# Half-by-half keeping of raw score blocks in the single-kind edge attention: split waits on the tensor engine and a new order on the scalar engine

A Trainium2 kernel in raw Bass, reviewed for correctness before it was run.

## The reference

~~~python
import numpy as np
import jax
import jax.numpy as jnp
def _softmax(x, axis=-1):
    return jax.nn.softmax(x, axis=axis)
def _gelu(x):
    return jax.nn.gelu(x, approximate=True)
def _silu(x):
    return jax.nn.silu(x)
def _sigmoid(x):
    return jax.nn.sigmoid(x)
def _layernorm(x, axis=-1, eps=1e-05):
    m = jnp.mean(x, axis=axis, keepdims=True)
    v = jnp.var(x, axis=axis, keepdims=True)
    return (x - m) / jnp.sqrt(v + eps)
def _scatter_add(tgt, idx, src, axis=0):
    return tgt.at[idx].add(src)
def _segment_sum(src, seg, n):
    return jax.ops.segment_sum(src, seg, n)
kernel_name = 'mk_adj_ffn_d2_adj_r2_478934'
def setup_inputs(seed: int=0):
    np.random.seed(seed)
    _w = jnp.asarray
    def _rec_inputs():
        import jax
        import jax.numpy as jnp
        _gk = jax.random.key(seed)
        x = -0.0002928 + 1 * jax.random.normal(jax.random.fold_in(_gk, 1), (8, 1024, 128), jnp.float32)
        _a = jax.random.bernoulli(jax.random.fold_in(_gk, 2), 0.0078125, (8, 1024, 1024))
        _a = jnp.logical_or(_a, jnp.swapaxes(_a, -1, -2))
        _a = jnp.logical_or(_a, jnp.eye(1024, dtype=bool))
        adj = _a.astype(jnp.int32)
        return (x, adj)
    x, adj = _rec_inputs()
    def _L0_gnn_setup():
        import jax, jax.numpy as jnp
        import numpy as np
        ALPHA = 0.2
        NEG_BIG = -9000000000000000.0
        key = jax.random.key(seed)
        k1, k2, k3, k4 = jax.random.split(key, 4)
        bs, N, Fin, Fout = (4, 2048, 128, 128)
        inp = jax.random.normal(k1, (bs, N, Fin), dtype=jnp.float32)
        adj = jax.random.randint(k2, (bs, N, N), 0, 2, dtype=jnp.int32)
        W = jax.random.normal(k3, (Fin, Fout), dtype=jnp.float32) * (1.414 / np.sqrt(Fin))
        a = jax.random.normal(k4, (2 * Fout, 1), dtype=jnp.float32) * 0.1
        return {'input': inp, 'adj': adj, 'W': W, 'a': a}
    _L0_gnn_all = _L0_gnn_setup()
    _L0_gnn_in = {k: v for k, v in _L0_gnn_all.items() if k in ('W', 'a')}
    del _L0_gnn_all
    def _L0_ffn_setup():
        import jax, jax.numpy as jnp
        import numpy as np
        E = 8
        K = 2
        D = 128
        H = 256
        DOUT = 128
        EPS = 1e-05
        key = jax.random.key(seed)
        ks = jax.random.split(key, 9)
        s = 0.02
        return {'x': jax.random.normal(ks[0], (4, 4096, D), jnp.float32), 'gamma': 1.0 + 0.05 * jax.random.normal(ks[1], (D,), jnp.float32), 'beta': 0.05 * jax.random.normal(ks[2], (D,), jnp.float32), 'Wr': 0.01 * jax.random.normal(ks[3], (D, E), jnp.float32), 'br': jnp.zeros((E,), jnp.float32), 'W1': s * jax.random.normal(ks[4], (E, D, H), jnp.float32), 'b1': s * jax.random.normal(ks[5], (E, H), jnp.float32), 'W2': s * jax.random.normal(ks[6], (E, H, DOUT), jnp.float32), 'b2': s * jax.random.normal(ks[7], (E, DOUT), jnp.float32)}
    _L0_ffn_all = _L0_ffn_setup()
    _L0_ffn_in = {k: v for k, v in _L0_ffn_all.items() if k in ('gamma', 'beta', 'Wr', 'br', 'W1', 'b1', 'W2', 'b2')}
    del _L0_ffn_all
    def _L1_gnn_setup():
        import jax, jax.numpy as jnp
        import numpy as np
        NEG_INF = -9000000000000000.0
        LEAKY_SLOPE = 0.2
        key = jax.random.key(seed)
        k1, k2, k3, k4, k5, k6 = jax.random.split(key, 6)
        B, N, D = (256, 200, 128)
        hidden = jax.random.normal(k1, (B, N, D), dtype=jnp.float32)
        adj = jax.random.randint(k2, (B, N, N), 0, 5, dtype=jnp.int32)
        a0 = jax.random.normal(k3, (D,), dtype=jnp.float32)
        a1 = jax.random.normal(k4, (D,), dtype=jnp.float32)
        a2 = jax.random.normal(k5, (D,), dtype=jnp.float32)
        a3 = jax.random.normal(k6, (D,), dtype=jnp.float32)
        return {'hidden': hidden, 'adj': adj, 'a0': a0, 'a1': a1, 'a2': a2, 'a3': a3}
    _L1_gnn_all = _L1_gnn_setup()
    _L1_gnn_in = {k: v for k, v in _L1_gnn_all.items() if k in ('a0', 'a1', 'a2', 'a3')}
    del _L1_gnn_all
    def _L1_ffn_setup():
        import jax, jax.numpy as jnp
        import numpy as np
        BN_EPS = 0.001
        def _bn(h, g, b, m, v):
            return g * (h - m) * jax.lax.rsqrt(v + BN_EPS) + b
        key = jax.random.key(seed)
        ks = jax.random.split(key, 8)
        B, F, Df = (128, 64, 128)
        E, H, D = (8, 128, 128)
        s1 = 1.0 / np.sqrt(Df)
        s2 = 1.0 / np.sqrt(H)
        return {'x': jax.random.normal(ks[0], (B, F, Df), jnp.float32), 'Wr': jax.random.normal(ks[1], (Df, E), jnp.float32) * s1, 'br': jnp.zeros((E,), jnp.float32), 'W1': jax.random.normal(ks[2], (E, Df, H), jnp.float32) * s1, 'b1': jnp.zeros((E, H), jnp.float32), 'g1': jnp.ones((E, H), jnp.float32), 'be1': jnp.zeros((E, H), jnp.float32), 'm1': jnp.zeros((E, H), jnp.float32), 'v1': jnp.ones((E, H), jnp.float32), 'W2': jax.random.normal(ks[3], (E, H, H), jnp.float32) * s2, 'b2': jnp.zeros((E, H), jnp.float32), 'g2': jnp.ones((E, H), jnp.float32), 'be2': jnp.zeros((E, H), jnp.float32), 'm2': jnp.zeros((E, H), jnp.float32), 'v2': jnp.ones((E, H), jnp.float32), 'Wo': jax.random.normal(ks[4], (E, H, D), jnp.float32) * s2, 'bo': jnp.zeros((E, D), jnp.float32)}
    _L1_ffn_all = _L1_ffn_setup()
    _L1_ffn_in = {k: v for k, v in _L1_ffn_all.items() if k in ('Wr', 'br', 'W1', 'b1', 'g1', 'be1', 'm1', 'v1', 'W2', 'b2', 'g2', 'be2', 'm2', 'v2', 'Wo', 'bo')}
    del _L1_ffn_all
    return {'x': x, 'adj': adj, 'L0_gnn_W': _L0_gnn_in['W'], 'L0_gnn_a': _L0_gnn_in['a'], 'L0_ffn_gamma': _L0_ffn_in['gamma'], 'L0_ffn_beta': _L0_ffn_in['beta'], 'L0_ffn_Wr': _L0_ffn_in['Wr'], 'L0_ffn_br': _L0_ffn_in['br'], 'L0_ffn_W1': _L0_ffn_in['W1'], 'L0_ffn_b1': _L0_ffn_in['b1'], 'L0_ffn_W2': _L0_ffn_in['W2'], 'L0_ffn_b2': _L0_ffn_in['b2'], 'L1_gnn_a0': _L1_gnn_in['a0'], 'L1_gnn_a1': _L1_gnn_in['a1'], 'L1_gnn_a2': _L1_gnn_in['a2'], 'L1_gnn_a3': _L1_gnn_in['a3'], 'L1_ffn_Wr': _L1_ffn_in['Wr'], 'L1_ffn_br': _L1_ffn_in['br'], 'L1_ffn_W1': _L1_ffn_in['W1'], 'L1_ffn_b1': _L1_ffn_in['b1'], 'L1_ffn_g1': _L1_ffn_in['g1'], 'L1_ffn_be1': _L1_ffn_in['be1'], 'L1_ffn_m1': _L1_ffn_in['m1'], 'L1_ffn_v1': _L1_ffn_in['v1'], 'L1_ffn_W2': _L1_ffn_in['W2'], 'L1_ffn_b2': _L1_ffn_in['b2'], 'L1_ffn_g2': _L1_ffn_in['g2'], 'L1_ffn_be2': _L1_ffn_in['be2'], 'L1_ffn_m2': _L1_ffn_in['m2'], 'L1_ffn_v2': _L1_ffn_in['v2'], 'L1_ffn_Wo': _L1_ffn_in['Wo'], 'L1_ffn_bo': _L1_ffn_in['bo']}
def reference(x, adj, L0_gnn_W, L0_gnn_a, L0_ffn_gamma, L0_ffn_beta, L0_ffn_Wr, L0_ffn_br, L0_ffn_W1, L0_ffn_b1, L0_ffn_W2, L0_ffn_b2, L1_gnn_a0, L1_gnn_a1, L1_gnn_a2, L1_gnn_a3, L1_ffn_Wr, L1_ffn_br, L1_ffn_W1, L1_ffn_b1, L1_ffn_g1, L1_ffn_be1, L1_ffn_m1, L1_ffn_v1, L1_ffn_W2, L1_ffn_b2, L1_ffn_g2, L1_ffn_be2, L1_ffn_m2, L1_ffn_v2, L1_ffn_Wo, L1_ffn_bo):
    import jax
    import jax.numpy as jnp
    def _L0_gnn_ref(input, adj, W, a):
        import jax, jax.numpy as jnp
        import numpy as np
        ALPHA = 0.2
        NEG_BIG = -9000000000000000.0
        h = jnp.matmul(input, W)
        Fout = W.shape[1]
        a1 = a[:Fout, 0]
        a2 = a[Fout:, 0]
        f1 = jnp.einsum('bnf,f->bn', h, a1)
        f2 = jnp.einsum('bnf,f->bn', h, a2)
        e = jax.nn.leaky_relu(f1[:, :, None] + f2[:, None, :], negative_slope=ALPHA)
        logits = jnp.where(adj > 0, e, NEG_BIG)
        attention = jax.nn.softmax(logits, axis=1)
        h_prime = jnp.matmul(attention, h)
        return jax.nn.elu(h_prime)
    def _L0_ffn_ref(x, gamma, beta, Wr, br, W1, b1, W2, b2):
        import jax, jax.numpy as jnp
        import numpy as np
        E = 8
        K = 2
        D = 128
        H = 256
        DOUT = 128
        EPS = 1e-05
        mu = jnp.mean(x, axis=-1, keepdims=True)
        var = jnp.mean(jnp.square(x - mu), axis=-1, keepdims=True)
        xn = (x - mu) * jax.lax.rsqrt(var + EPS) * gamma + beta
        logits = jnp.einsum('bsd,de->bse', xn, Wr) + br
        top_vals, top_idx = jax.lax.top_k(logits, K)
        w = jax.nn.softmax(top_vals, axis=-1)
        w_full = jnp.einsum('bsk,bske->bse', w, jax.nn.one_hot(top_idx, E, dtype=w.dtype))
        y = jnp.zeros(x.shape[:-1] + (DOUT,), x.dtype)
        for e in range(E):
            h = jax.nn.gelu(jnp.einsum('bsd,dh->bsh', xn, W1[e]) + b1[e], approximate=False)
            y_e = jnp.einsum('bsh,hd->bsd', h, W2[e]) + b2[e]
            y = y + y_e * w_full[..., e, None]
        return y
    def _L1_gnn_ref(hidden, adj, a0, a1, a2, a3):
        import jax, jax.numpy as jnp
        import numpy as np
        NEG_INF = -9000000000000000.0
        LEAKY_SLOPE = 0.2
        def edge_score(a):
            s = jnp.einsum('bid,bjd->bij', hidden * a, hidden)
            return jax.nn.leaky_relu(s, LEAKY_SLOPE)
        e0, e1, e2, e3 = (edge_score(a0), edge_score(a1), edge_score(a2), edge_score(a3))
        alpha = jnp.where(adj == 1, e0, NEG_INF)
        alpha = jnp.where(adj == 2, e1, alpha)
        alpha = jnp.where(adj == 3, e2, alpha)
        alpha = jnp.where(adj == 4, e3, alpha)
        alpha = jax.nn.softmax(alpha, axis=-1)
        return jnp.matmul(alpha, hidden)
    def _L1_ffn_ref(x, Wr, br, W1, b1, g1, be1, m1, v1, W2, b2, g2, be2, m2, v2, Wo, bo):
        import jax, jax.numpy as jnp
        import numpy as np
        BN_EPS = 0.001
        def _bn(h, g, b, m, v):
            return g * (h - m) * jax.lax.rsqrt(v + BN_EPS) + b
        feat = jnp.mean(x, axis=0)
        w = jax.nn.softmax(feat @ Wr + br, axis=-1)
        h = jnp.einsum('bfd,edh->bfeh', x, W1) + b1
        h = jax.nn.relu(_bn(h, g1, be1, m1, v1))
        h = jnp.einsum('bfeh,ehk->bfek', h, W2) + b2
        h = jax.nn.relu(_bn(h, g2, be2, m2, v2))
        y = jnp.einsum('bfeh,ehd->bfed', h, Wo) + bo
        return jnp.einsum('bfed,fe->bfd', y, w)
    x = x + _L0_gnn_ref(_layernorm(x, axis=-1), adj, L0_gnn_W, L0_gnn_a)
    x = x + _L0_ffn_ref(_layernorm(x, axis=-1), L0_ffn_gamma, L0_ffn_beta, L0_ffn_Wr, L0_ffn_br, L0_ffn_W1, L0_ffn_b1, L0_ffn_W2, L0_ffn_b2)
    x = x + _L1_gnn_ref(_layernorm(x, axis=-1), adj, L1_gnn_a0, L1_gnn_a1, L1_gnn_a2, L1_gnn_a3)
    x = x + _L1_ffn_ref(_layernorm(x, axis=-1), L1_ffn_Wr, L1_ffn_br, L1_ffn_W1, L1_ffn_b1, L1_ffn_g1, L1_ffn_be1, L1_ffn_m1, L1_ffn_v1, L1_ffn_W2, L1_ffn_b2, L1_ffn_g2, L1_ffn_be2, L1_ffn_m2, L1_ffn_v2, L1_ffn_Wo, L1_ffn_bo)
    return x
_drawn_inputs = setup_inputs
def setup_inputs(seed=0):
    import zlib
    import numpy as np
    out = dict(_drawn_inputs(seed))
    spreads = {'L0_ffn_br': (0.0, 0.1),
     'L1_ffn_br': (0.0, 0.8),
     'L1_ffn_b1': (0.0, 0.675),
     'L1_ffn_g1': (1.0, 0.6),
     'L1_ffn_be1': (0.0, 0.731),
     'L1_ffn_m1': (0.0, 0.676),
     'L1_ffn_v1': (1.0, 0.6),
     'L1_ffn_b2': (0.0, 0.484),
     'L1_ffn_g2': (1.0, 0.6),
     'L1_ffn_be2': (0.0, 0.528),
     'L1_ffn_m2': (0.0, 0.503),
     'L1_ffn_v2': (1.0, 0.6),
     'L1_ffn_bo': (0.0, 0.356)}
    factors = {'L0_ffn_gamma': 6.413, 'L0_ffn_beta': 6.795, 'L0_ffn_b1': 8.0}
    for name, (base, spread) in spreads.items():
        noise = np.random.default_rng([zlib.crc32(name.encode()), seed]).standard_normal(out[name].shape)
        drawn = base * np.exp(spread * noise) if base else spread * noise
        out[name] = jnp.asarray(drawn.astype(out[name].dtype))
    for name, factor in factors.items():
        out[name] = (out[name] * factor).astype(out[name].dtype)
    return out
~~~

## The kernel before

This version passed the check below.

Parts that the change does not touch are left out, as marked.

~~~python
from contextlib import ExitStack
from itertools import accumulate
import concourse.bass as bass
from concourse import mybir
F32 = mybir.dt.float32
BF16 = mybir.dt.bfloat16
I32 = mybir.dt.int32
ALU = mybir.AluOpType
ACT = mybir.ActivationFunctionType
AX_X = mybir.AxisListType.X
P = 128
HALF = 512
SLOPE = 0.2
BLOCKED = -float(2 ** 55)
EPS = 1e-5
BN_EPS = 1e-3
class Count:
    def __init__(self):
        self.base, self.n = 0, 0
    def next(self):
        self.n += 1
        return self.base + self.n
# ... lines 23 to 30 left out
def wait(eng, sem, value):
    if not isinstance(value, int) or value > 0:
        eng.wait_ge(sem, value)
def reached(n, k):
    return not isinstance(n, int) or n >= k
def program(nc, x, adj, p, out):
    B, N, D = x.shape
    NT = N // P
    E = p["L0_ffn_W1"].shape[0]
    HID = p["L0_ffn_W1"].shape[2]
    HC = HID // P
    assert D == P and N == 2 * HALF and HID == 2 * P and E * HID == 2 * N and E * P == N and N == NT * P
    with ExitStack() as whole:
        sems = []
        def sem(name):
            sems.append(name)
            return whole.enter_context(nc.semaphore(name))
        def sb(name, shape, dt=F32, ctx=whole):
            return ctx.enter_context(nc.sbuf_tensor(name, shape, dt))
        X = sb("X", [P, B * N])
# ... lines 51 to 59 left out
        WIDE = P + 2 + E
# ... lines 61 to 83 left out
        XTN = sb("XTN", [P, B * N])
# ... lines 85 to 87 left out
        kept_masks = nc.dram_tensor("masks", [B, P, NT * N], BF16).ap()
# ... lines 89 to 181 left out
        CHOSEN, SHARE, ROW = (sb(n, [P, B * 2 * NT]) for n in ("CHOSEN", "SHARE", "ROW"))
        ROW_I = sb("ROW_I", [P, B * 2 * NT], I32)
        NB = 2 * B * N // HALF + E - 1
        FROM, TO, EXPERT, NEED = (sb(n, [1, NB], I32) for n in ("FROM", "TO", "EXPERT", "NEED"))
        EACH = 16 * 2 * NT
        AT_I = [sb(f"AT_I{q}", [P, 2 * NT], I32) for q in range(2)]
        shift8, TMP = sb("shift8", [P, E]), sb("TMP", [P, B * 2 * NT])
        BLOCK = HALF
        SEATS = B * N + BLOCK
        SPARE = E * SEATS
        sorted_x = nc.dram_tensor("sorted_x", [E * SEATS + BLOCK, P], F32).ap()
        sorted_y = nc.dram_tensor("sorted_y", [NB * BLOCK, P], F32).ap()
# ... lines 194 to 196 left out
        SENT_LOW, SENT_ALL = (B // 2 - 1) * EACH, B // 2 * EACH
        FT = sb("FT", [P, N])
# ... lines 199 to 204 left out
        EARLY, RING = 12, 8
        TAKEN, TO_READY, UNTIL_READY = 5, 10, 11
        with ExitStack() as ctx:
            def tile(name, shape, dt=F32):
                return sb(name, shape, dt, ctx)
            ADJ = XTN[:, :].bitcast(I32).rearrange("p (t n) -> p t n", t=NT)
            HELD = NT * N // 2
            NMW = tile("NMW", [P, 2 * HELD])
            NM = NMW[:, :].bitcast(BF16).rearrange("p (q t n) -> p q t n", q=2, t=NT)
            seen = tile("seen", [P, 2, 2, N], BF16)
            one_row = tile("one_row", [P, HALF], BF16)
            ST, MV = tile("ST", [P, NT, 6]), tile("MV", [P, NT, 2])
            SPREAD, LESS_R, SPREAD_R, ROOT_R = (tile(n, [P, 2, NT]) for n in ("SPREAD", "LESS_R", "SPREAD_R", "ROOT_R"))
            ROOT = tile("ROOT", [P, 3, NT])
            XNT = tile("XNT", [P, N])
            H = tile("H", [P, 2, NT, WIDE])
            F2 = tile("F2", [P, 2, NT])
            F3 = tile("F3", [P, 3, NT], BF16)
            FR = tile("FR", [P, NT])
            F1R = tile("F1R", [P, 2, P], BF16)
            R4, Y = tile("R4", [P, 2, N]), tile("Y", [P, 4, N])
            NMX, Z, RZ = (tile(n, [P, 4]) for n in ("NMX", "Z", "RZ"))
            HS = tile("HS", [P, 3, P])
            EL, XR = Vo, [V1, V2]
            XG = tile("XG", [P, 3, NT, E])
            LG, Q, OH1, OH2, L2, SEAT = (tile(n, [P, NT, E]) for n in ("LG", "Q", "OH1", "OH2", "L2", "SEAT"))
            m1, m2, dd, ex, s1 = (tile(n, [P, NT]) for n in ("m1", "m2", "dd", "ex", "s1"))
            CH = tile("CH", [P, NT + 1, E], BF16)
            NEXT = tile("NEXT", [P, E])
# ... lines 234 to 247 left out
            T = [ctx.enter_context(nc.psum_tensor(f"T{i}", [P, N], F32)) for i in range(2)]
            O = ctx.enter_context(nc.psum_tensor("O", [P, N], F32))
            M = [ctx.enter_context(nc.psum_tensor(f"M{i}", [P, HALF], F32)) for i in range(2)]
# ... lines 251 to 267 left out
            LAST, G, STATS, PCOL = B - 1, B * NT, 1, 4
            RK_AT = 3 * WIDE
# ... lines 270 to 278 left out
            XB = part("XB").rearrange("p (k t d) -> p k t d", k=3, t=4)
# ... lines 280 to 282 left out
            YB = NMW[:, HELD:2 * HELD].rearrange("p (k t d) -> p k t d", k=RING, t=4)
            GE = R4[:, :, :].rearrange("p q (c n) -> p q c n", c=HC)
            bN, bU, bY = ([t[:, h * HALF:(h + 1) * HALF] for h in range(2)] for t in (T[0], T[1], O))
            XP = [m[:, :] for m in M]
# ... lines 287 to 291 left out
            JOIN, NORM, TURN, LATE, ROWS_STEP = 27, 33, 35, 17, 2 * E + 1
            OTHERS, ROWS_FROM = RING + 1, RING + 1
            assert HC == 2 and NB == 39 and NT == 8 and ROWS_FROM + E < 18 and EARLY + 16 - 4 <= 24 < JOIN and RING + E // 2 == EARLY == RING + 4
            block = ctx.enter_context(nc.Block(no_gpsimd_drain=True))
            THIRD = [(0, 3), (3, 6), (6, 8)]
            MH = [M[0], M[1], M[0]]
# ... lines 298 to 535 left out
            def _(pe):
                def turn_x(b, h):
                    pe.wait_ge(x_loaded[b % 4], 16 * (b // 4 + 1))
                    if h == 0:
                        if b >= 1:
                            pe.wait_ge(h_ready[2], b)
                        if b >= 3 and not late_rank(b - 1):
                            pe.wait_ge(rk_read, b - 2)
                    elif b >= 1:
# ... lines 545 to 587 left out
                def rank(b):
# ... lines 589 to 592 left out
                    RK = ranks_of(b)
# ... lines 594 to 672 left out
                TB, TC, PL = M[0][:, 0:1 + E], M[1][:, 0:5 * NB + 2], M[1][:, HALF // 2:HALF // 2 + P]
# ... lines 674 to 753 left out
            def _(act):
                def copy_xnt(b, h):
                    act.wait_ge(xnt_ps[h], b + 1)
                    if b >= 1:
                        act.wait_ge(h_ps[2], b)
                    nc.scalar.copy(XNT[:, h * HALF:(h + 1) * HALF], M[h][:, :]).then_inc(xnt_ready[h], 1)
                def copy_h(b, k):
                    act.wait_ge(h_ps[k], b + 1)
# ... lines 762 to 764 left out
                    first, end = THIRD[k]
                    nc.scalar.copy(H[:, b % 2, first:end, :].rearrange("p t d -> p (t d)"), MH[k][:, 0:(end - first) * WIDE]
                                   ).then_inc(h_ready[k], 1)
                def relu(g):
# ... lines 769 to 804 left out
                def first_weights(k):
# ... lines 806 to 812 left out
                    expert[k] = act.value_load(EXPERT[0:1, k:k + 1], min_val=0, max_val=E - 1)
                    nc.scalar.copy(B1E[:, k % 2, :], pcol[:, bass.ds(expert[k] * HC + at["L0_ffn_b1"], HC)])
                    nc.scalar.copy(W1E[:, k % 2, :], W1[:, bass.ds(expert[k] * HID, HID)]).then_inc(w1_ready, 1)
                def second_weights(k):
                    if k >= 2:
                        act.wait_ge(out_ready, k - 1)
                    nc.scalar.copy(W2E[:, k % 2, :], W2[:, bass.ds(expert[k] * HC * P, HC * P)]).then_inc(w2_ready, 1)
                for h in range(2):
                    copy_xnt(0, h)
# ... lines 822 to 869 left out
                def copy_x0(h):
                    act.wait_ge(x0_done, X0_TURNED)
                    nc.scalar.copy(x0t[:, h * HALF:(h + 1) * HALF], XP[h][:, :]).then_inc(x0_done, 1)
                prob(G - 1)
                copy_bx(0)
# ... lines 875 to 893 left out
            def _(dve):
# ... lines 895 to 956 left out
                def shift(g):
# ... lines 958 to 960 left out
                    v.tensor_tensor_reduce(Y[:, g % 4, :], T[g % 2][:, :], R4[:, g % 2, :], -SLOPE, 3.0e38, ALU.add,
                                           ALU.min, NMX[:, g % 4:g % 4 + 1]).then_inc(y_ready, 1)
                def share(g):
                    b, c = g // NT, g % NT
# ... lines 965 to 970 left out
                def elu(b):
                    for h in range(2):
                        dve.wait_ge(ex_ready, 2 * b + h + 1)
                        el = EL[:, h * HALF:(h + 1) * HALF]
                        v.scalar_tensor_tensor(out=el, in0=el, scalar=1.0, in1=O[:, h * HALF:(h + 1) * HALF], op0=ALU.min,
                                               op1=ALU.max).then_inc(el_ready, 1)
                def add(b):
# ... lines 978 to 1004 left out
                def seat(b):
                    q = b % 2
                    dve.wait_ge(rk_ps, b + 1)
                    RK = ranks_of(b)
# ... lines 1009 to 1055 left out
                TB, TC, PL = M[0][:, 0:1 + E], M[1][:, 0:5 * NB + 2], M[1][:, HALF // 2:HALF // 2 + P]
# ... lines 1057 to 1289 left out
        def either(name):
            if name not in shared_sems:
                shared_sems[name] = sem("c_" + name)
            return shared_sems[name]
        def edge_attention(kinds, ctx, pre):
            def tile(name, shape, dt=F32):
                return sb(pre + name, shape, dt, ctx)
            ADJ = tile("ADJ", [P, 4, N], I32)
            NK = tile("NK", [P, 2, kinds, N], BF16)
            AK = tile("AK", [P, 2, kinds, P])
            ST, MV, RS = tile("ST", [P, NT, 6]), tile("MV", [P, NT, 2]), tile("RS", [P, 2, NT])
            MVN, RSN = tile("MVN", [P, NT, 2]), tile("RSN", [P, 2, NT])
            YG = W1[:, :].rearrange("p (k d) -> p k d", d=P)
            ROW_B = tile("ROW_B", [P, 2 * NT], I32)
            XN = tile("XN", [P, N])
            XNN = b20
            XB, XT = W2, tile("XT", [P, 2 * N])
            ACC = tile("ACC", [P, 2, N]) if kinds > 1 else None
            R4, Y, PR, PT = (tile(n, [P, 2, N]) for n in ("R4", "Y", "PR", "PT"))
            MX, NMX, Z, RZ = (tile(n, [P, 2]) for n in ("MX", "NMX", "Z", "RZ"))
            T = [ctx.enter_context(nc.psum_tensor(f"{pre}T{i}", [P, N], F32)) for i in range(2)]
            TP = [ctx.enter_context(nc.psum_tensor(f"{pre}TP{i}", [P, HALF], F32)) for i in range(2)]
            O = ctx.enter_context(nc.psum_tensor(pre + "O", [P, HALF], F32))
            M = ctx.enter_context(nc.psum_tensor(pre + "M", [P, HALF], F32))
# ... lines 1314 to 1323 left out
            K = kinds
            LAST = B - 1
# ... lines 1326 to 1380 left out
            def _(pe):
# ... lines 1382 to 1430 left out
                def batch(b, first, last):
                    for r in range(NT):
                        scores(b, r)
                        if not last and r == 6:
                            turn_x(b + 1, 0, first)
                        if r >= 1:
                            turn_p(b, r - 1)
                        elif not first:
                            turn_p(b - 1, NT - 1)
                        if r >= 2:
                            attend(b, r - 2)
                        elif not first:
                            attend(b - 1, NT - 2 + r)
                        if not first and r in (4, 5):
                            turn_next(b - 1, r - 4, 2 * b + 2)
                        if not last and r == 6:
                            turn_x(b + 1, 1)
                for h in range(2):
# ... lines 1449 to 1457 left out
            def _(act):
                def copy_xt(b, h):
                    act.wait_ge(xt_ps, 2 * b + h + 1)
                    wait(act, t_ready, (b - 1) * NT * K)
                    wait(act, made, (b - 1) * NT)
                    nc.scalar.copy(XT[:, bass.ds((b % 2) * N + h * HALF, HALF)], M[:, :]).then_inc(xt_ready, 1)
                def copy_next(b, h):
                    act.wait_ge(nt_ps, 2 * b + h + 1)
                    nc.scalar.copy(XTN[:, bass.ds(b * N + h * HALF, HALF)], M[:, :]).then_inc(nt_ready, 1)
                def relu(b, r):
                    g = b * NT + r
                    wait(act, y_ready, g - 1)
                    if K > 1:
                        act.wait_ge(t_ready, g * K + 1)
                        nc.scalar.copy(ACC[:, r % 2, :], T[0][:, :]).then_inc(t_read, 1)
                        act.wait_ge(acc_ready, g * (K - 1) + K - 1)
                        nc.scalar.activation(R4[:, r % 2, :], ACC[:, r % 2, :], ACT.Relu, scale=4.0).then_inc(r4_ready, 1)
# ... lines 1475 to 1484 left out
                def copy_p(b, r):
                    g = b * NT + r
                    act.wait_ge(tp_ps[0], g + 1)
                    wait(act, pv_done, g - 1)
                    nc.scalar.copy(PT[:, r % 2, 0:HALF], TP[0][:, :]).then_inc(tp_read[0], 1)
                def batch(b, first, last):
                    for r in range(NT):
                        relu(b, r)
                        if not last and r == 6:
                            copy_xt(b + 1, 0)
                        if r >= 1:
                            copy_p(b, r - 1)
                        elif not first:
                            copy_p(b - 1, NT - 1)
                        prob(b, r)
                        if not first and r in (4, 5):
                            copy_next(b - 1, r - 4)
                        if not last and r == 6:
                            copy_xt(b + 1, 1)
                for h in range(2):
# ... lines 1505 to 1511 left out
            def _(dve):
# ... lines 1513 to 1576 left out
                def batch(b, first, last):
                    for r in range(NT):
                        if not (last and r == NT - 1):
                            make(b + (r + 1) // NT, (r + 1) % NT)
                        shift(b, r)
                        if r >= 1:
                            copy_p(b, r - 1)
                        elif not first:
                            copy_p(b - 1, NT - 1)
                        if r >= 2:
                            add(b, r - 2)
                        elif not first:
                            add(b - 1, NT - 2 + r)
                        if not first:
                            if r == 1:
                                stats_next(b - 1)
                            if r == 3:
                                norm_next(b - 1)
                        if not last:
                            for k in range(2):
                                if r == ((2, 3) if first else (0, 2))[k]:
# ... lines 1598 to 1605 left out
                batch(0, True, False)
                with dve.Fori(1, LAST) as b:
                    step.loop(b - 1, 10)
                    batch(b, False, False)
                step.end(LAST - 1)
                batch(LAST, False, True)
                copy_p(LAST, NT - 1)
                add(LAST, NT - 2)
                add(LAST, NT - 1)
        def one_kind(ctx):
            def tile(name, shape, dt=F32):
                return sb("f_" + name, shape, dt, ctx)
            RING = 4
            MK = tile("MK", [P, RING, N], BF16)
            XN, XT, XTA = tile("XN", [P, 2, N]), tile("XT", [P, 2, N]), tile("XTA", [P, 2, N])
            R4, Y, PT = tile("R4", [P, 2, N]), tile("Y", [P, 3, N]), tile("PT", [P, 2, N])
            LOW, Z, RZ = tile("LOW", [P, RING]), tile("Z", [P, RING]), tile("RZ", [P, RING])
            ST, MV, RS = tile("ST", [P, NT, 6]), tile("MV", [P, NT, 2]), tile("RS", [P, 2, NT])
            STN, MVN, RSN = tile("STN", [P, NT, 6]), tile("MVN", [P, 2, NT, 2]), tile("RSN", [P, 2, NT])
            YG = [w[:, :].rearrange("p (k d) -> p k d", d=P) for w in (W1, W2)]
            XNN = b20
            RAW = tile("RAW", [P, NT * (NT - 1) // 2 * P])
            T = [ctx.enter_context(nc.psum_tensor(f"f_T{i}", [P, N], F32)) for i in range(2)]
            TP = [ctx.enter_context(nc.psum_tensor(f"f_TP{i}", [P, HALF], F32)) for i in range(2)]
            O = ctx.enter_context(nc.psum_tensor("f_O", [P, HALF], F32))
            M = ctx.enter_context(nc.psum_tensor("f_M", [P, HALF], F32))
            def xn(b):
                return FT[:, :] if b == 0 else XN[:, b % 2, :]
            def xt(b):
                return x0t if b == 0 else XT[:, b % 2, :]
            def xta(b):
                return x0ta if b == 0 else XTA[:, b % 2, :]
            def mask(g):
                return mask0[:, g * N:(g + 1) * N] if g < RING else MK[:, g % RING, :]
            (mv_ready, rs_ready, xn_ready, dstep, pstep, m_ps, m_read, xta_ready, t_ready, r4_ready, y_ready, pr_ready,
             pv_done, x_added, next_mv_ready, next_rs_ready, next_xn_ready, ft_ready, joined) = (either(n) for n in (
                 "mv_ready", "rs_ready", "xn_ready", "dve_step", "pool_step", "xt_ps", "xt_ready", "made", "t_ready",
                 "r4_ready", "y_ready", "pr_ready", "pv_done", "x_added", "next_mv_ready", "next_rs_ready", "next_xn_ready",
                 "ft_ready", "joined"))
            barred = either("barred")
            raw_ready, raw_kept = either("raw_ready"), either("raw_kept")
            tp_ps, pt_ready = ([either(f"{n}{h}") for h in range(2)] for n in ("tp_ps", "tp_read"))
            gathered = [either(n) for n in ("gathered0", "gathered1", "acc_ready", "xb_ready")]
            loaded = [either(f"adj_loaded{i}") for i in range(RING)]
            LAST, G = B - 1, B * NT
            turned = {}
            def turn_at(b, r):
                own, after = None, None
                if b < LAST:
                    if r == (6 if b == 0 else 5):
                        after = ("x", b + 1, 0)
                    if r == (7 if b == 0 else 6):
                        own = ("x", b + 1, 1)
                    if b > 0 and r == 7:
                        after = ("n", b - 1, 0)
                    if b > 1 and r == 0:
                        after = ("n", b - 2, 1)
                elif r in (0, 6, 7):
                    after = ("n", b - 2 + (r > 0), (1, 0, 1)[(0, 6, 7).index(r)])
                return own, after
            uses = []
            for b_ in range(B):
                for r_ in range(NT):
                    uses += [u for u in turn_at(b_, r_) if u]
            nth = {u: i for i, u in enumerate(uses)}
            assert len(nth) == len(uses) == 4 * B - 4
            def raw(r, c):
                at_ = (r * NT - r * (r + 1) // 2 + c - r - 1) * P
                return RAW[:, at_:at_ + P]
            def right(r, h):
                return max(r + 1, 4 * h), 4 * h + 4
            raw_at = {}
            for g_ in range(G):
                for h_ in range(2):
                    if right(g_ % NT, h_)[0] < right(g_ % NT, h_)[1]:
                        raw_at[g_, h_] = len(raw_at) + 1
            def keep_raw(engine, copy, g):
                r = g % NT
                for h in range(2):
                    if (g, h) in raw_at:
                        lo, hi = right(r, h)
                        engine.wait_ge(raw_ready, raw_at[g, h])
                        at_ = (r * NT - r * (r + 1) // 2 + lo - r - 1) * P
                        copy(RAW[:, at_:at_ + (hi - lo) * P], T[g % 2][:, lo * P:hi * P]).then_inc(raw_kept, 1)
            block = ctx.enter_context(nc.Block(no_gpsimd_drain=True))
            @block.sync
            def _(sp):
                for g in range(RING, G):
                    if g >= 2 * RING:
                        sp.wait_ge(y_ready, g - RING + 1)
                    sp.dma_start(MK[:, g % RING, :], kept_masks[g // NT, :, g % NT * N:(g % NT + 1) * N]
                                 ).then_inc(loaded[g % RING], 16)
            @block.gpsimd
            def _(pool):
                step = Count()
                def gather(b, tiles):
                    for t in tiles:
                        if t == 0 and b >= 4:
                            pool.wait_ge(joined, 2 * NT * (b - 2))
                        if t % 2 == 0 and b > 2:
                            pool.wait_ge(gathered[t // 2], 64 * (b - 2))
                        for k in range(2):
                            at_ = b * 2 * NT + k * NT + t
                            nc.gpsimd.indirect_dma_start(YG[b % 2][:, k * NT + t, :], None, sorted_y,
                                                         bass.IndirectOffsetOnAxis(ap=ROW_I[:, at_:at_ + 1], axis=0)
                                                         ).then_inc(gathered[t // 2], 16)
                def root(b):
                    ln_root(pool, b - 1, MV, RS, pstep, step, mv_ready, rs_ready)
                def root_next(b):
                    ln_root(pool, b, MVN[:, b % 2, :, :], RSN, pstep, step, next_mv_ready, next_rs_ready)
                def feature(b):
                    pool.wait_ge(m_read, nth["n", b, 1] + 1)
                    if b == 0:
                        pool.wait_ge(pv_done, NT)
                        nc.gpsimd.tensor_copy(FT[:, :], XTN[:, 0:N]).then_inc(ft_ready, 1)
                        return
                    pool.wait_ge(ft_ready, b)
                    nc.gpsimd.tensor_tensor(FT[:, :], FT[:, :], XTN[:, b * N:(b + 1) * N], ALU.add).then_inc(ft_ready, 1)
                for b in range(B):
                    for r in range(NT):
                        if b + 2 < B:
                            if b == 0 and r == 0:
                                for q in range(2):
                                    pool.wait_ge(yb_stored[q], 16 * ((NB + 1 - q) // 2))
                            pool.wait_ge(t_ready, b * NT + r + 1)
                            gather(b + 2, (r,))
                        if r == 1 and b > 1:
                            feature(b - 2)
                        if r == 3 and b < LAST:
                            root(b + 1)
                        if r == 4 and b > 0:
                            root_next(b - 1)
                feature(LAST - 1)
                pool.wait_ge(ft_ready, B - 1)
            @block.tensor
            def _(pe):
                def turn(use):
                    kind, b, h = use
                    pe.wait_ge(next_xn_ready if kind == "n" else xn_ready, b + (kind == "n"))
                    if nth[use] > 0:
                        pe.wait_ge(m_read, nth[use])
                    for t in range(4 * h, 4 * h + 4):
                        src = XNN[:, t * P:(t + 1) * P] if kind == "n" else xn(b)[:, t * P:(t + 1) * P]
                        i = pe.transpose(M[:, t % 4 * P:(t % 4 + 1) * P], src, ident[:, :])
                    i.then_inc(m_ps, 1)
                def scores(g):
                    b, r = g // NT, g % NT
                    if r == 0 and b >= 1:
                        pe.wait_ge(xta_ready, 2 * b)
                    if g >= 2:
                        pe.wait_ge(y_ready, g - 1)
                    if r > 0:
                        pe.wait_ge(raw_kept, raw_at[g - 1, 1])
                    def half(h):
                        first = True
                        for c in range(4 * h, min(r, 4 * h + 4)):
                            pe.matmul(T[g % 2][:, c * P:(c + 1) * P], raw(c, r), ident[:, :], start=first,
                                      stop=False, is_transpose=True)
                            first = False
                        if r < 4 * h + 4:
                            lo = max(r, 4 * h)
                            i = pe.matmul(T[g % 2][:, lo * P:(h + 1) * HALF], xta(b)[:, r * P:(r + 1) * P],
                                          xt(b)[:, lo * P:(h + 1) * HALF], start=first, stop=(h == 1 or (g, 0) in raw_at))
                            if (g, h) in raw_at:
                                i.then_inc(raw_ready, 1)
                    def bar():
                        if g == 0:
                            pe.wait_ge(late_loaded, 16 * E // 2 * (len(late_loads) + 1))
                        if g >= RING:
                            pe.wait_ge(loaded[g % RING], 16 * (g // RING))
                        if (g, 0) in raw_at:
                            pe.wait_ge(raw_kept, raw_at[g, 0])
                        return pe.matmul(T[g % 2][:, 0:HALF], identb[:, :], mask(g)[:, 0:HALF], start=False, stop=True,
                                         skip_group_check=(g, 0) in raw_at)
                    half(0)
                    half(1)
                    bar().then_inc(t_ready, 1)
                def turn_p(g):
                    pe.wait_ge(pr_ready, g + 1)
                    for h in range(2):
                        if g >= 1:
                            pe.wait_ge(pt_ready[h], g)
                        for c in range(4 * h, 4 * h + 4):
                            i = pe.transpose(TP[h][:, c % 4 * P:(c % 4 + 1) * P], Y[:, g % 3, c * P:(c + 1) * P], ident[:, :])
                        i.then_inc(tp_ps[h], 1)
                def attend(g):
                    b = g // NT
                    if g >= 1:
                        pe.wait_ge(x_added, g)
                    for h in range(2):
                        pe.wait_ge(pt_ready[h], g + 1)
                        for c in range(4 * h, 4 * h + 4):
                            i = pe.matmul(O[:, 0:P], PT[:, g % 2, c * P:(c + 1) * P], xn(b)[:, c * P:(c + 1) * P],
                                          start=(c == 0), stop=(c == NT - 1))
                    i.then_inc(pv_done, 1)
                for g in range(G):
                    own, after = turn_at(g // NT, g % NT)
                    scores(g)
                    if own:
                        turn(own)
                    if g >= 3:
                        attend(g - 3)
                    if g >= 2:
                        turn_p(g - 2)
                    if after:
                        turn(after)
                attend(G - 3)
                turn_p(G - 2)
                attend(G - 2)
                turn_p(G - 1)
                attend(G - 1)
            @block.scalar
            def _(act):
                def copy_turned(use):
                    kind, b, h = use
                    act.wait_ge(m_ps, nth[use] + 1)
                    if kind == "n":
                        dst = XTN[:, b * N + h * HALF:b * N + (h + 1) * HALF]
                    else:
                        dst = XT[:, b % 2, h * HALF:(h + 1) * HALF]
                        if b >= 3:
                            act.wait_ge(t_ready, (b - 1) * NT)
                            act.wait_ge(xta_ready, 2 * b - 4)
                    nc.scalar.copy(dst, M[:, :]).then_inc(m_read, 1)
                def relu(g):
                    act.wait_ge(t_ready, g + 1)
                    if g >= 2:
                        act.wait_ge(y_ready, g - 1)
                    nc.scalar.activation(R4[:, g % 2, :], T[g % 2][:, :], ACT.Relu, scale=4.0).then_inc(r4_ready, 1)
                def prob(g):
                    act.wait_ge(y_ready, g + 1)
                    if g >= RING:
                        act.wait_ge(x_added, g - RING + 1)
                    nc.scalar.activation(Y[:, g % 3, :], Y[:, g % 3, :], ACT.Exp, bias=LOW[:, g % RING:g % RING + 1], scale=-1.0,
                                         accum_out=Z[:, g % RING:g % RING + 1]).then_inc(pr_ready, 1)
                def copy_p(g):
                    for h in range(2):
                        act.wait_ge(tp_ps[h], g + 1)
                        if g >= 2:
                            act.wait_ge(pv_done, g - 1)
                        nc.scalar.copy(PT[:, g % 2, h * HALF:(h + 1) * HALF], TP[h][:, :]).then_inc(pt_ready[h], 1)
                for g in range(G):
                    own, after = turn_at(g // NT, g % NT)
                    if g >= 1:
                        prob(g - 1)
                    keep_raw(act, nc.scalar.copy, g)
                    relu(g)
                    if own:
                        copy_turned(own)
                    if g >= 2:
                        copy_p(g - 2)
                    if after:
                        copy_turned(after)
                prob(G - 1)
                copy_p(G - 2)
                copy_p(G - 1)
            @block.vector
            def _(dve):
                step = Count()
                v = nc.vector
                stats_at, next_stats_at = {}, {}
                def rows(b, t):
                    return X[:, (b * NT + t) * P:(b * NT + t + 1) * P]
                def shift(g):
                    if g == 0:
                        dve.wait_ge(late_loaded, 16 * E // 2 * (len(late_loads) + 1))
                    if g >= RING:
                        dve.wait_ge(loaded[g % RING], 16 * (g // RING))
                    dve.wait_ge(r4_ready, g + 1)
                    v.tensor_tensor(R4[:, g % 2, HALF:N], R4[:, g % 2, HALF:N], mask(g)[:, HALF:N], ALU.add).then_inc(barred, 1)
                    dve.wait_ge(barred, g + 1)
                    if g >= 3:
                        dve.wait_ge(tp_ps[1], g - 2)
                    v.tensor_tensor_reduce(Y[:, g % 3, :], T[g % 2][:, :], R4[:, g % 2, :], -SLOPE, 3.0e38, ALU.add, ALU.min,
                                           LOW[:, g % RING:g % RING + 1]).then_inc(y_ready, 1)
                def add(g):
                    dve.wait_ge(pr_ready, g + 1)
                    v.reciprocal(RZ[:, g % RING:g % RING + 1], Z[:, g % RING:g % RING + 1]).then_inc(dstep, 1)
                    dve.wait_ge(dstep, step.next())
                    dve.wait_ge(pv_done, g + 1)
                    xb = rows(g // NT, g % NT)
                    v.scalar_tensor_tensor(out=xb, in0=O[:, 0:P], scalar=RZ[:, g % RING:g % RING + 1], in1=xb, op0=ALU.mult,
                                           op1=ALU.add).then_inc(x_added, 1)
                def stats_next(g):
                    dve.wait_ge(x_added, g + 1)
                    v.bn_stats(STN[:, g % NT, :], rows(g // NT, g % NT)).then_inc(dstep, 1)
                    next_stats_at[g] = step.next()
                def mean_next(g):
                    dve.wait_ge(dstep, next_stats_at[g])
                    i = v.bn_aggr(MVN[:, g // NT % 2, g % NT, :], STN[:, g % NT, :])
                    if g % NT == NT - 1:
                        i.then_inc(next_mv_ready, 1)
                def norm_next(b):
                    if b >= 1:
                        dve.wait_ge(m_ps, nth["n", b - 1, 1] + 1)
                    ln_apply(dve, b, MVN[:, b % 2, :, :], RSN[:, 1, :], XNN, 0, next_rs_ready, next_xn_ready)
                def join(b, tiles):
                    for k in range(2):
                        for t in tiles:
                            if k == 0 and b == 1:
                                dve.wait_ge(early, 32 * 2 * NT)
                            elif k == 0:
                                dve.wait_ge(gathered[t // 2], 64 * (b - 1))
                            else:
                                dve.wait_ge(joined, joined_at[b, t])
                            at_ = (b * 2 + k) * NT + t
                            v.scalar_tensor_tensor(out=rows(b, t), in0=(y1 if b == 1 else YG[b % 2])[:, k * NT + t, :], scalar=SHARE[:, at_:at_ + 1],
                                                   in1=rows(b, t), op0=ALU.mult, op1=ALU.add).then_inc(joined, 1)
                            joined_at[b, t] = joins.next()
                def stats(b, tiles):
                    for t in tiles:
                        dve.wait_ge(joined, joined_at[b, t])
                        v.bn_stats(ST[:, t, :], rows(b, t)).then_inc(dstep, 1)
                        stats_at[b, t] = step.next()
                def mean(b, tiles):
                    for t in tiles:
                        dve.wait_ge(dstep, stats_at[b, t])
                        i = v.bn_aggr(MV[:, t, :], ST[:, t, :])
                        if t == NT - 1:
                            i.then_inc(mv_ready, 1)
                def norm(b):
                    if b >= 3:
                        dve.wait_ge(pv_done, (b - 1) * NT)
                    dve.wait_ge(rs_ready, b)
# ... lines 1930 to 1980 left out
        with ExitStack() as ctx:
            def tile(name, shape, dt=F32):
                return sb(name, shape, dt, ctx)
            S, G, LAST = 2 * E, 2 * E * B, B - 1
            AGO = 20
            BIAS, WBC = tile("BIAS", [P, N]), tile("WBC", [P, E, N])
# ... lines 1987 to 1989 left out
            ST, MV, RS = tile("dST", [P, NT, 6]), tile("dMV", [P, NT, 2]), tile("dRS", [P, 2, NT])
            H1, GW = (tile(n, [P, 2, HALF]) for n in ("H1", "dGW"))
            H2 = tile("H2", [P, AGO - 8, HALF])
            XNN = b20
            U1, U2, Y, M = ([ctx.enter_context(nc.psum_tensor(f"e{n}{i}", [P, HALF], F32)) for i in range(2)]
# ... lines 1995 to 2222 left out
_PARAMS = (["L0_gnn_W", "L0_gnn_a"] + [f"L0_ffn_{n}" for n in ("gamma", "beta", "Wr", "br", "W1", "b1", "W2", "b2")]
# ... lines 2224 to 2226 left out
def kernel(**inputs):
# ... lines 2228 to 2232 left out
    for name in ["x", "adj"] + _PARAMS:
        a = np.ascontiguousarray(inputs[name])
        arrays[f"in_{name}"] = a
        given[name] = nc.dram_tensor(f"in_{name}", a.shape, mybir.dt.from_np(a.dtype), kind="ExternalInput").ap()
    x, adj = given.pop("x"), given.pop("adj")
    out = nc.dram_tensor("out_x", x.shape, F32, kind="ExternalOutput").ap()
# ... lines 2239 to 2241 left out
~~~

## The change

The attention scores are symmetric, so blocks right of the diagonal are saved in `RAW` and transposed back for later rows. The change shortens the chain from one row's scores to the next by handling the halves of a row separately. The tensor engine starts `half(0)` once the blocks that half needs are kept, and waits for the rest only before `half(1)`. The scalar engine keeps the left half first, so the mask matmul can go, then runs `prob` and `relu`, and copies the right half after `relu`, off the vector engine's path.

~~~diff
--- before.py
+++ after.py
@@ -1678,16 +1678,8 @@
             for g_ in range(G):
                 for h_ in range(2):
                     if right(g_ % NT, h_)[0] < right(g_ % NT, h_)[1]:
                         raw_at[g_, h_] = len(raw_at) + 1
-            def keep_raw(engine, copy, g):
-                r = g % NT
-                for h in range(2):
-                    if (g, h) in raw_at:
-                        lo, hi = right(r, h)
-                        engine.wait_ge(raw_ready, raw_at[g, h])
-                        at_ = (r * NT - r * (r + 1) // 2 + lo - r - 1) * P
-                        copy(RAW[:, at_:at_ + (hi - lo) * P], T[g % 2][:, lo * P:hi * P]).then_inc(raw_kept, 1)
             block = ctx.enter_context(nc.Block(no_gpsimd_drain=True))
             @block.sync
             def _(sp):
                 for g in range(RING, G):
@@ -1753,10 +1745,8 @@
                     if r == 0 and b >= 1:
                         pe.wait_ge(xta_ready, 2 * b)
                     if g >= 2:
                         pe.wait_ge(y_ready, g - 1)
-                    if r > 0:
-                        pe.wait_ge(raw_kept, raw_at[g - 1, 1])
                     def half(h):
                         first = True
                         for c in range(4 * h, min(r, 4 * h + 4)):
                             pe.matmul(T[g % 2][:, c * P:(c + 1) * P], raw(c, r), ident[:, :], start=first,
@@ -1776,9 +1766,13 @@
                         if (g, 0) in raw_at:
                             pe.wait_ge(raw_kept, raw_at[g, 0])
                         return pe.matmul(T[g % 2][:, 0:HALF], identb[:, :], mask(g)[:, 0:HALF], start=False, stop=True,
                                          skip_group_check=(g, 0) in raw_at)
+                    if r > 0:
+                        pe.wait_ge(raw_kept, raw_at[g - r + min(r - 1, 3), int(r > 3)])
                     half(0)
+                    if r > 0:
+                        pe.wait_ge(raw_kept, raw_at[g - 1, 1])
                     half(1)
                     bar().then_inc(t_ready, 1)
                 def turn_p(g):
                     pe.wait_ge(pr_ready, g + 1)
@@ -1826,8 +1820,16 @@
                         if b >= 3:
                             act.wait_ge(t_ready, (b - 1) * NT)
                             act.wait_ge(xta_ready, 2 * b - 4)
                     nc.scalar.copy(dst, M[:, :]).then_inc(m_read, 1)
+                def keep_raw(g, h):
+                    if (g, h) not in raw_at:
+                        return
+                    r = g % NT
+                    lo, hi = right(r, h)
+                    at_ = (r * NT - r * (r + 1) // 2 + lo - r - 1) * P
+                    act.wait_ge(raw_ready, raw_at[g, h])
+                    nc.scalar.copy(RAW[:, at_:at_ + (hi - lo) * P], T[g % 2][:, lo * P:hi * P]).then_inc(raw_kept, 1)
                 def relu(g):
                     act.wait_ge(t_ready, g + 1)
                     if g >= 2:
                         act.wait_ge(y_ready, g - 1)
@@ -1845,12 +1847,13 @@
                             act.wait_ge(pv_done, g - 1)
                         nc.scalar.copy(PT[:, g % 2, h * HALF:(h + 1) * HALF], TP[h][:, :]).then_inc(pt_ready[h], 1)
                 for g in range(G):
                     own, after = turn_at(g // NT, g % NT)
+                    keep_raw(g, 0)
                     if g >= 1:
                         prob(g - 1)
-                    keep_raw(act, nc.scalar.copy, g)
                     relu(g)
+                    keep_raw(g, 1)
                     if own:
                         copy_turned(own)
                     if g >= 2:
                         copy_p(g - 2)
~~~

## The check

The check is the build for the chip, then a run in the instruction-level simulator with its race detector on. The run must end, and the outputs must be finite and agree with the reference within bounds. The ways it can end:

A. it passes
B. a data race: two accesses to the same memory (SBUF, PSUM or DRAM) that nothing orders, a PSUM bank conflict among them
C. a semaphore race: a wait that different increments can meet, or an increment or clear that is not ordered with a wait and can change what the wait sees
D. deadlock or hang: instructions wait on each other for ever, whether the build finds the cycle, the simulator stops, or the run times out
E. NaN or inf turns up in an output or on the way
F. wrong values: finite, but they differ from the reference by more than the check allows
G. a read of memory that was never written or still holds another tile's data, or an access out of bounds
H. the build refuses the kernel: no space, an operand or instruction that the hardware rules do not allow, or a check of the builder such as low-precision accumulation
I. the chip stops the program with an error

## The review, before the run

**Counts.** `raw_at` numbers the halves in order (g,0), (g,1). Half 0 exists for r = 0..2 and half 1 for r = 0..6, so there are 10 per batch. PE raises `raw_ready` in that order. ACT alone raises `raw_kept`, and `keep_raw(g, 0)` … `keep_raw(g, 1)` preserves the order, so no wait can be met by a different increment.

**New wait index.** `half(0)` of row r reads `raw(c, r)` for c < min(r, 4).
- For r = 1..3 the newest block is row r-1, half 0. The index gives `raw_at[g-1, 0]`, which exists.
- For r = 4..7 it is row 3, half 1. `g - r + 3` with `int(r>3)` = 1 gives it.
- `half(1)` reads rows 4..r-1, half 1, covered by `raw_at[g-1, 1]`.

No key is missing.

**RAW overlap.** `keep_raw(g, 1)` may now run during `half(0)` of g+1. For r ≤ 2 it writes columns 4..7 of row r while PE reads column r+1 ≤ 3. For r = 3 PE waits for that very copy. For r ≥ 4 ACT writes row r while PE reads rows 0..3. All are disjoint. Across batches, the first keep follows a PE matmul issued after every old read.

**T reuse.** `scores(g+2)` overwrites `T[g%2]`. `y_ready` covers relu and shift of g. The late copy of half 1 is covered by the `raw_at[g, 1]` wait inside `scores(g+1)`. A row with r = 7 has nothing to keep, so the missing wait at r = 0 is harmless.

**Deadlock.** `keep_raw(g, 0)` now precedes `prob(g-1)`.
- Before `scores(g)`, PE needs `pr_ready` only up to `turn_p(g-3)` and `attend(g-4)`.
- `add(g-1)` also needs `pv_done` from a later PE trip, so nothing feeding `scores(g)` can be queued behind it.
- `relu(g)` needs the bar, which needs `keep_raw(g, 0)`, and `half(1)`, which needs `keep_raw(g-1, 1)` from the previous ACT trip.

There is no cycle.

**Values.** The bar writes only `T[g % 2][:, 0:HALF]`. The right half's mask is added to R4, and `shift` only reads T. Copying half 1 after relu therefore still sees raw scores. Start and stop flags are unchanged.

**PE beside ACT.** `keep_raw(g, 0)` reads bank 0 of `T[g%2]` while `half(1)` writes bank 1. The bar waits for `raw_at[g, 0]` before writing bank 0. This is safe.

**ACT beside DVE, the least trusted place.** `relu(g)` raises `r4_ready`; ACT then issues the copy from `T[g % 2][:, lo * P:hi * P]` for h = 1. DVE waits for `r4_ready >= g + 1`, adds the mask in SBUF, waits for its own `barred`, and issues `tensor_tensor_reduce(Y[:, g % 3, :], T[g % 2][:, :], …)`. That reads both banks of the same tensor.

Nothing makes DVE wait for `raw_kept`, and nothing makes this copy wait for `y_ready`. For r = 0..6 of every batch, two engines read the right-hand bank of `T[g%2]` on all 128 partitions with no order between them.

Previously both copies came before `relu(g)`, so `r4_ready` ordered them before DVE's read. The Trainium skill's PSUM page counts ScalarE and VectorE reads of one bank and quadrant as a collision, with disjoint columns and read against read included.

Timing hides much of it. The copy costs about 186 + 427 = 613 ns, and DVE's 512-column add costs about 690 ns before its PSUM read starts at bank 0. That is luck of durations, and a detector working from semaphore order would not credit it. The open question is whether it reports two reads of a bank; if it checks only pairs with a write, the version passes.

**Build.** Shapes and operands are unchanged, and the removed helper has no remaining caller in the code shown.

Chances: A 0.38, B 0.54, C 0.01, D 0.03, E 0.005, F 0.015, G 0.01, H 0.01, I 0.00.

Forecast: B

## The result

The version failed with a data race.

~~~text
PsumBankConflict: PSUM bank conflict (core 0): DVE READ(f_T0) and the earlier Activation READ(f_T0) both use PSUM bank 1, partitions 0-31, and nothing orders them: the earlier instruction is Activation instruction #378 and engine DVE is only synchronized with Activation instructions through #377. Two engines may not access one 2048-byte PSUM bank within the same 32-partition quadrant at the same time, reads included and whether or not their bytes overlap (here partitions 0-127 on Activation and 0-127 on DVE): the bank is one single-ported RAM per partition and the hardware does not arbitrate. On trn2 the NEFF runs to completion and NRT reports TRAINIUM_NC_ERROR_TYPE_PSUM_COLLISION (NRT_EXEC_COMPLETED_WITH_ERR, code 1004), a colliding read can return corrupted data and a colliding Activation or DVE write is mostly dropped; measured for every pairing of a PE write, an Activation read or write and a DVE read or write in one block, clean across quadrants and across banks. Order the two with a semaphore wait, or put them on different banks. (neuron-cc's scheduler fences such pairs, in a pass concourse does not run; Tile serializes the accesses to each PSUM bank.)
Prior Instruction I-17071 : ACT TensorCopy wait:S[c_raw_ready]>=2 out=[dt.float32@f_RAW_set+384:[[3584, 128], [1, 512]]] in=[dt.float32@f_T0_set+512:[[1024, 128], [1, 512]]]  update:S[c_raw_kept]++1
Current Instruction I-18066 : DVE TENSOR_TENSOR_REDUCE_ADD_MIN wait:S[c_barred]>=1 out=[dt.float32@f_Y_set:[[3072, 128], [1, 1024]], dt.float32@f_LOW_set:[[4, 128], [1, 1]]] in=[dt.float32@f_T0_set:[[1024, 128], [1, 1024]], dt.float32@f_R4_set:[[2048, 128], [1, 1024]], 300000000000000000000000000000000000000, -0.2] isa_opcode=174 verify=True op_name=TENSOR_TENSOR_REDUCE_ADD_MIN rd1_en=True subdim=0 shape=CustomDveShape.TTSS imm2=0.0 row=2 perf_max=0 stateful=False 
~~~

## The repair

A later version passed the same check. Against the failing version:

~~~diff
--- before.py
+++ after.py
@@ -1871,18 +1871,20 @@
                     return X[:, (b * NT + t) * P:(b * NT + t + 1) * P]
                 def shift(g):
                     if g == 0:
                         dve.wait_ge(late_loaded, 16 * E // 2 * (len(late_loads) + 1))
                     if g >= RING:
                         dve.wait_ge(loaded[g % RING], 16 * (g // RING))
                     dve.wait_ge(r4_ready, g + 1)
                     v.tensor_tensor(R4[:, g % 2, HALF:N], R4[:, g % 2, HALF:N], mask(g)[:, HALF:N], ALU.add).then_inc(barred, 1)
                     dve.wait_ge(barred, g + 1)
+                    if (g, 1) in raw_at:
+                        dve.wait_ge(raw_kept, raw_at[g, 1])
                     if g >= 3:
                         dve.wait_ge(tp_ps[1], g - 2)
                     v.tensor_tensor_reduce(Y[:, g % 3, :], T[g % 2][:, :], R4[:, g % 2, :], -SLOPE, 3.0e38, ALU.add, ALU.min,
                                            LOW[:, g % RING:g % RING + 1]).then_inc(y_ready, 1)
                 def add(g):
                     dve.wait_ge(pr_ready, g + 1)
                     v.reciprocal(RZ[:, g % RING:g % RING + 1], Z[:, g % RING:g % RING + 1]).then_inc(dstep, 1)
                     dve.wait_ge(dstep, step.next())
                     dve.wait_ge(pv_done, g + 1)
~~~

## Why

**The fault.** The change moved the scalar engine's copy of the right half from before `relu(g)` to after it. The scalar loop now runs `keep_raw(g, 0)`, `prob(g-1)`, `relu(g)`, `keep_raw(g, 1)`. The last call issues `nc.scalar.copy(RAW[:, at_:at_ + (hi - lo) * P], T[g % 2][:, lo * P:hi * P]).then_inc(raw_kept, 1)`, which for h = 1 reads the second bank of `T[g % 2]`.

The vector engine's `shift(g)` was left as it stood. It waits with `dve.wait_ge(r4_ready, g + 1)`, adds the mask into `R4`, and waits for its own `barred`. It then issues `v.tensor_tensor_reduce(Y[:, g % 3, :], T[g % 2][:, :], ...`, which reads both banks. `r4_ready` is raised by `relu(g)`, so it vouches for every scalar instruction up to `relu(g)` and none after it. `barred` is raised by the vector engine and orders it only with itself.

Before the change, both copies were issued ahead of `relu(g)` on the same in-order engine. `r4_ready` then covered them without anyone having to say so.

**The message, counted out.** The scalar copy waits for `c_raw_ready` at 2, and `raw_at[0, 1]` is 2. Its output starts at `RAW` element 384. For r = 0, lo = 4, `at_` is (0 - 0 + 4 - 0 - 1) * 128 = 384. Its input starts at column 4 * 128 = 512 of `f_T0` and is 512 wide, which is all of the second bank. This is `keep_raw(0, 1)`.

The vector instruction waits for `c_barred` at 1 and writes `Y` and `LOW` at offset 0, so it is `shift(0)`. The checker says the copy is scalar instruction #378 and that the vector engine is synchronized only through #377. With g = 0 there is no `prob`, and `relu(0)` comes directly before the copy, so #377 fits `relu(0)`.

**The repair.** Its only two lines are `if (g, 1) in raw_at:` and `dve.wait_ge(raw_kept, raw_at[g, 1])`, placed before the `tensor_tensor_reduce`.
- Only the scalar engine raises `raw_kept`, in the order in which `raw_at` is numbered. The value `raw_at[g, 1]` is therefore reached exactly when that copy completes. For g = 0 it is 2.
- The condition skips r = 7, where nothing lies right of the diagonal and there is no copy to wait for.
- No cycle arises. The copy needs only `raw_ready` from `half(1)`, which the tensor engine has raised before `t_ready` lets `relu(g)` run.
- The wait comes after the mask add, so that add may still overlap the copy.

This is a cure and not a silencing: the two reads of the bank can no longer overlap. The split waits in `scores`, the change's other half, are not part of the fault, and they stand in the version that passed. Putting `keep_raw(g, 1)` back before `relu(g)` should also restore the order (not run).

**Not settled.** The message shows one pair only. That the same gap existed for r = 0 to 6 of every batch is read from the code. Nothing shown says whether the two reads overlapped in simulated time; the message says only that nothing orders them.

## On a chip

It could do harm: the Trainium skill's PSUM page measures a ScalarE read against a VectorE read of one bank and quadrant as raising `PSUM_COLLISION` (status 1004) with mostly wrong data in the colliding reads, and the tool message gives the same status and says that a colliding read can return corrupted data. A wrong copy in `RAW` would feed the scores of later rows. Whether the two reads would meet in time in this kernel is not shown, since the mask add and the reduce's pass through the first bank give the copy a head start.

## The review in hindsight

The review was right, in both the letter and the place. The deciding step was to ask what `r4_ready` still guarantees once the copy stands behind `relu(g)`: "Nothing makes DVE wait for `raw_kept`, and nothing makes this copy wait for `y_ready`." It compared this with the old order, where `r4_ready` covered both copies. It also put the timing estimate aside as "luck of durations".

Its remaining doubt, "whether it reports two reads of a bank", kept 0.38 on a pass. The page it cited counts reads against reads as a collision, and the check lists a PSUM bank conflict among the races, so less weight there would have been justified.

The pieces it closed as safe (the index of the first wait, the overlap in `RAW`, the reuse of `T`, the deadlock argument) agree with the repaired version passing with those lines unchanged. For the reuse of `T` the pass is weaker evidence, because the added wait also puts the late copy before `y_ready`.

## What to carry to other kernels

When an instruction moves past the one that raises a semaphore, list every waiter on that semaphore and ask which of them relied on the moved instruction being covered. Here no wait on `r4_ready` changed, yet it came to promise less.

If the moved instruction has a completion semaphore of its own, the other reader can wait on that, as late as just before its own access to the bank; check that the awaited count cannot be reached without that instruction and that the new wait closes no cycle.
